# Two layers of convolution or mixing with top-2 routed low-rank experts

A Trainium2 kernel in raw Bass, and a series of changes to it. Each change is traced through the code, then its result is given.

The kernel works on 32 tiles of 128 rows by 1024 columns, with one instruction queue per engine in a single block. In layer 0 the tensor engine forms the convolution and base products in PSUM, and the vector engine picks two experts per row and computes a place for each. The pool queue scatters the listed rows to `hs_dram` by indirect DMA, and 80 listed tiles then pass through the expert products into `zs_dram`. Layer 1 gathers two rows per token, adds the stored `x1` tile, mixes, and adds base and expert products before the sync queue stores the output. The queues are ordered against each other by semaphores, and in the tile loops most wait counts are functions of the tile number.

## The inputs

The reference program's inputs, by name, type and shape:

~~~text
x: float32 [64, 64, 1024]
cond_128: float32 [64, 128]
fside_S_0: float32 [64]
L0_cond_weight: float32 [64, 16, 9]
L0_cond_c_weight: float32 [64, 128]
L0_ffn_base_w: float32 [1024, 1024]
L0_ffn_base_b: float32 [1024]
L0_ffn_A: float32 [64, 1024]
L0_ffn_B: float32 [16, 1024, 64]
L0_ffn_router_w: float32 [16, 1024]
L1_cond_W0: float32 [128, 128]
L1_cond_b0: float32 [128]
L1_cond_W1: float32 [128, 128]
L1_cond_b1: float32 [128]
L1_cond_W2: float32 [128, 8]
L1_cond_b2: float32 [8]
L1_cond_weight: float32 [8, 64, 64, 1]
L1_cond_bias_k: float32 [8, 64]
L1_ffn_base_W: float32 [1024, 1024]
L1_ffn_gate_W: float32 [28, 1024]
L1_ffn_lora_A: float32 [28, 8, 1024]
L1_ffn_lora_B: float32 [28, 1024, 8]
~~~

## The kernel

This version passes the check below. Parts that the changes do not touch are left out, as marked.

~~~python
from contextlib import ExitStack
import concourse.bass as bass
from concourse import mybir
F32 = mybir.dt.float32
F32R = mybir.dt.float32r
U32 = mybir.dt.uint32
I32 = mybir.dt.int32
ALU = mybir.AluOpType
ACT = mybir.ActivationFunctionType
AX = mybir.AxisListType
P = 128
NS, C, L = 64, 64, 1024
TILES = NS * C // P
HALF = 512
GROUPS, CI, TAPS, PAD = 4, 16, 9, 4
BLK = 8
NB = L // BLK
NG = 2 * GROUPS
KC = L // P
E0, R0 = 16, 64
AR = R0 + E0
E1, R1 = 28, 8
ER1 = E1 * R1
K1 = ER1 // 2
GC = E1 + ER1
MIX = 8
EPS = 1e-6
CAP = TILES * P + P
LISTED = 2 * TILES + E0
SCALE0, SCALE1 = 32.0 / 64.0, 16.0 / 8.0
LO = BLK - 1
SLOTS = 3 * BLK - 1
ROUTE0, ROUTE1 = 16, 10
B0, B1 = 3 * P, HALF
def base_columns(b, width):
    return slice(min(b * width, L), min((b + 1) * width, L))
SM0, SM1 = L - 2 * B0, 0
RK = 448
W0B = (B0, B0, SM0 + AR)
W1B = (B1, B1, GC)
PREP_A = 3 * KC
PREP = PREP_A + 2 * KC
def build(nc, x, cond, side, conv_w, ctx_w, w0, bias0, loraA0, loraB0, router, cW0, cb0, cW1, cb1,
          cW2, cb2, mix_w, mix_b, w1, gate, loraA1, loraB1, out):
    ctx = ExitStack()
    with ctx:
        def sem(name):
            return ctx.enter_context(nc.semaphore(name))
        def sb(stack, name, shape, dt=F32):
            return stack.enter_context(nc.sbuf_tensor(name, shape, dt))
        bank = [ctx.enter_context(nc.psum_tensor(n, [P, HALF], F32))
# ... lines 52 to 56 left out
        def scratch(name, shape):
            return nc.dram_tensor(name, shape, F32, kind="Internal").ap()
# ... lines 59 to 80 left out
        onehot = sb(ctx, "onehot", [P, 2, E0])
        before = sb(ctx, "before", [P, 2, E0])
        listed = sb(ctx, "listed", [P, 2, 2, R0])
        place = sb(ctx, "place", [P, 2], I32)
        placef = sb(ctx, "placef", [P, 2])
        rank = sb(ctx, "rank", [P, TILES, 2])
        chosen = sb(ctx, "chosen", [P, TILES, 2])
        odd = sb(ctx, "odd", [P, 2], U32)
        oddf = sb(ctx, "oddf", [P, 2])
        w22 = sb(ctx, "w22", [P, 2, 2])
        lg = sb(ctx, "lg", [P, 32])
        top8 = sb(ctx, "top8", [P, 8])
        idx = sb(ctx, "idx", [P, 8], U32)
        idxf = sb(ctx, "idxf", [P, 2])
        negm = sb(ctx, "negm", [P, 1])
        exsum = sb(ctx, "exsum", [P, 1])
        e12 = sb(ctx, "e12", [P, 2])
        e12sum = sb(ctx, "e12sum", [P, 1])
        den = sb(ctx, "den", [P, 1])
        rden = sb(ctx, "rden", [P, 1])
        w12 = sb(ctx, "w12", [P, 2])
        comb1 = sb(ctx, "comb1", [P, 32])
        ex = comb1
        comb2 = sb(ctx, "comb2", [P, 32])
        comb = sb(ctx, "comb", [P, 32])
        s0 = ExitStack()
        w0h, w0l = {}, {}
        for b in (2, 0, 1):
            w0h[b] = sb(s0, f"w0h{b}", [P, KC, W0B[b]], F32R)
            w0l[b] = sb(s0, f"w0l{b}", [P, KC, W0B[b]], F32R)
        pro = ExitStack()
        w0nat = sb(pro, "w0nat", [P, KC, L])
        arnat = sb(pro, "arnat", [AR, L])
        traw = sb(pro, "traw", [P, 2, BLK, C])
        taps = sb(pro, "taps", [CI, SLOTS, C])
        mixnat = sb(pro, "mixnat", [P, 4, 2, C])
        convnat = sb(pro, "convnat", [C, CI * TAPS])
        cnat = sb(pro, "cnat", [NS, P])
# ... lines 119 to 139 left out
        alias = ExitStack()
        x8 = sb(alias, "x8", [P, NG, NB + 1])
        alias.close()
        x8l = sb(s0b, "x8l", [P, NG, NB + 1], F32R)
        mid = sb(s0b, "mid", [P, L])
        bnat_stack = ExitStack()
        bnat = [sb(bnat_stack, f"bnat{j}", [P, BLK, 2, R0]) for j in range(2)]
        bnat_stack.close()
        bnat += [xb[j].ap().rearrange("p (j e r) -> p j e r", j=BLK, e=2) for j in range(2)]
        yh.append(sb(s0b, "yh1", [P, KC, P], F32R))
        yl.append(sb(s0b, "yl1", [P, KC, P], F32R))
        w1nat = sb(s0b, "w1nat", [64, HALF])
        odd_piece = ExitStack()
        lbnat = sb(odd_piece, "lbnat", [64, E1, R1])
        odd_piece.close()
        gnat = sb(s0b, "gnat", [E1, 96])
        lanat = sb(s0b, "lanat", [K1, 2, 64])
        stage = [sb(s0b, f"stage_{s}", [P, 508], F32R) for s in ("hi", "lo")]
        s0b.close()
        s1b = ExitStack()
        x1h = sb(s1b, "x1h", [P, L], F32R)
        x1l = sb(s1b, "x1l", [P, L], F32R)
        mixh = sb(s1b, "mixh", [P, P], F32R)
        mixl = sb(s1b, "mixl", [P, P], F32R)
        mprod = sb(s1b, "mprod", [P, MIX, C])
        msum = sb(s1b, "msum", [P, C])
        mbrow = sb(s1b, "mbrow", [P, 1])
        hx1 = sb(s1b, "hx1", [P, ER1])
        mid1 = sb(s1b, "mid1", [P, L])
        h1h = sb(s1b, "h1h", [K1, 2, P], F32R)
        h1l = sb(s1b, "h1l", [K1, 2, P], F32R)
# ... lines 171 to 233 left out
            s.y_lo = [sem(f"{tag}_y_lo{b}") for b in range(2)]
            s.route = sem(f"{tag}_route")
            s.exp = sem(f"{tag}_exp")
            if tag == "l1":
                s.hx = sem("l1_hx")
                s.hT_ps, s.hT_hi, s.hT_lo = sem("l1_hT_ps"), sem("l1_hT_hi"), sem("l1_hT_lo")
                s.z_ps = [sem(f"l1_z_ps{h}") for h in range(banks)]
            s.z_out = [sem(f"{tag}_z_out{h}") for h in range(banks)]
            return s
        a0, a1 = layer("l0", 3), layer("l1", 2)
        small_done = sem("small_done")
        base_done = [sem(f"base_done{b}") for b in range(3)]
        xr_in = [sem(f"xr_in{u}") for u in range(2)]
        ga_in = [sem(f"ga_in{u}") for u in range(2)]
        gpos_ready, ga_sum, x1_ready = sem("gpos_ready"), sem("ga_sum"), sem("x1_ready")
        carried = sem("carried")
        listed_ready, before_ready, rank_ps, place_ready, listed_out = (
            sem(n) for n in ("listed_ready", "before_ready", "rank_ps", "place_ready", "listed_out"))
        upper_ready, zeros_ready, count_ps, tab, pad_ready, pad_out, tab_ready, place1_ready = (
            sem(n) for n in ("upper_ready", "zeros_ready", "count_ps", "tab", "pad_ready", "pad_out", "tab_ready",
                             "place1_ready"))
        ht_in = [sem(f"ht_in{v}") for v in range(4)]
        zs_out = [sem(f"zs_out{v}") for v in range(4)]
        ht_ps, hh_ready, hl_ready, zt_ps, zt_act, zt_dve = (
            sem(n) for n in ("ht_ps", "hh_ready", "hl_ready", "zt_ps", "zt_act", "zt_dve"))
        x1_hi, x1_lo = sem("x1_hi"), sem("x1_lo")
        mbrow_ready = sem("mbrow_ready")
        mprod_done, msum_done, mix_hi, mix_lo, mix_zero = (sem(n) for n in ("mprod_done", "msum_done", "mix_hi", "mix_lo", "mix_zero"))
        w1_back = [sem(f"w1_back{b}") for b in range(3)]
        lb_in = sem("lb_in")
        out_stored = [sem(f"out_stored{u}") for u in range(2)]
# ... lines 265 to 275 left out
        lb_st = [d.rearrange("k p (i o) -> i p k o", o=64) for d in lb_dram]
        def row(ap, n):
            return ap.rearrange("(a n) -> a n", a=1).to_broadcast([n, ap.shape[0]])
        def pbank(q):
            return (tp[0], tp[1], cp[0], cp[1])[(q if q < PREP_A else q - PREP_A + 2) % 4]
        def prep_places(w, b):
            for q in range(PREP_A):
                n, k = divmod(q, KC)
                yield w[n][:, k, :], pbank(q)[:, 0:W0B[n]]
            for q in range(PREP_A, PREP):
                k, hj = divmod(q - PREP_A, 2)
                yield (b[:, k, :].rearrange("q (p j) -> q j p", j=BLK)[:, 4 * hj:4 * hj + 4, :],
                       pbank(q)[:, :].rearrange("q (j p) -> q j p", p=P))
        def exists(t):
            return not isinstance(t, int) or t < TILES
        def y_places(s, y, b):
            if s is a0:
                return (y[:, :, C * b:C * (b + 1)].rearrange("p j (g c) -> p g j c", c=CI),
                        tp[b][:, :].rearrange("p (g j c) -> p g j c", g=GROUPS, c=CI))
            return y[:, 4 * b:4 * b + 4, :], tp[b][:, :].rearrange("p (k r) -> p k r", r=P)
        block = ctx.enter_context(nc.Block())
        @block.sync
        def _(sp):
            def load_x(i, u):
                sp.dma_start(xin[u][:, :], x_t[2 * i + u]).then_inc(x_in[u], 16)
            def spread_x(t):
                sp.wait_ge(xd_ready, t + 1)
                for n in range(NG):
                    sp.dma_start(x8[:, n, :], xd[CI * n:CI * (n + 1), :, :]).then_inc(x8_in, 16)
            def load_w1(i, u):
                sp.dma_start(w1nat[:, :], w1_t[u, i]).then_inc(w1_in, 16)
                if u == 0:
                    with nc.allow_non_contiguous_dma(reason="rank-8 rows"):
                        sp.dma_start(lbnat[:, :, :], lb_t[i]).then_inc(w1_in, 32)
                else:
                    sp.dma_start(gnat[:, 0:64], gate_t[i]).then_inc(w1_in, 16)
                    sp.dma_start(lanat[:, :, :], la_t[i]).then_inc(w1_in, 16)
            def store_w1(i, u, t):
                for s, done in ((0, w1_hi), (1, w1_lo)):
                    sp.wait_ge(done, t + 1)
                    src = stage[s][:, :].bitcast(F32)
                    sp.dma_start(w1_st[s][u, i], src[:, 0:256].rearrange("p (k o) -> p k o", o=64))\
                      .then_inc(w1_stored, 16)
                    if u == 0:
                        sp.dma_start(lb_st[s][i], src[0:K1, 256:384].rearrange("p (k o) -> p k o", o=64))\
                          .then_inc(w1_stored, 16)
                    else:
                        sp.dma_start(g_st[s][i], src[0:64, 256:256 + GC]).then_inc(w1_stored, 16)
            def store_x1(i, u):
                for b in range(3):
                    sp.wait_ge(a0.z_out[b], 2 * i + u + 1)
                sp.dma_start(x1_t[2 * i + u], xb[u][:, :]).then_inc(x1_stored[u], 16)
# ... lines 328 to 340 left out
            sp.dma_start(w2[:, :], cW2).then_inc(mlp_in, 16)
            sp.dma_start(b2b[:, :], row(cb2, NS)).then_inc(mlp_in, 16)
            for s in range(2):
                sp.dma_start(mixbias[:, s, :], mix_b).then_inc(mlp_in, 16)
# ... lines 345 to 347 left out
            for j in range(KC):
# ... lines 349 to 352 left out
                if j == 1:
                    sp.dma_start(bias0b[:, :], row(bias0, P)).then_inc(bias0_in, 16)
                    load_x(0, 1)
                    load_w1(0, 0)
# ... lines 357 to 382 left out
            sp.wait_ge(att_ready, 1)
            sp.dma_start(att_dram.rearrange("s t k -> t s k"), att[:, :]).then_inc(att_stored, 16)
            sp.wait_ge(att_stored, 16)
            sp.wait_ge(a0.c_ps[1], TILES)
            for s in range(2):
                sp.dma_start(attb[64 * s:64 * (s + 1), :, :].rearrange("p t k -> p (t k)"),
                             row(att_dram[s].rearrange("t k -> (t k)"), 64)).then_inc(attb_in, 16)
            def load_back(b, s):
                src = g_dram[s] if b == 2 else w1_dram[s][:, base_columns(b, B1)]
                sp.dma_start((w1h, w1l)[s][b][:, :, :].bitcast(F32), src.rearrange("(k p) c -> p k c", p=P))\
                  .then_inc(w1_back[b], 16)
# ... lines 394 to 402 left out
            def load_ht(j, v):
                at = sp.value_load(tab_row[0:1, j, :], min_val=0, max_val=E0 * CAP // P - 1)
                sp.dma_start(ht[v][:, :], hs_t[at]).then_inc(ht_in[v], 16)
            def listed_out_and_in(i, v, more=True):
                j = 4 * i + v
                sp.wait_ge(zt_act, j + 1)
                sp.wait_ge(zt_dve, j + 1)
                sp.dma_start(zs_t[j], zt[v][:, :]).then_inc(zs_out[v], 16)
                if more:
                    load_ht(j + 4, v)
            sp.wait_ge(listed_out, 32 * TILES)
            sp.wait_ge(pad_out, 16 * E0)
            sp.wait_ge(tab_ready, 3)
            for v in range(4):
                load_ht(v, v)
            for v in range(4):
                listed_out_and_in(0, v)
            with sp.Fori(1, LISTED // 4 - 1) as i:
                for v in range(4):
                    listed_out_and_in(i, v)
            for v in range(4):
                listed_out_and_in(LISTED // 4 - 1, v, more=False)
            def load_xr(i, u):
                sp.dma_start(xr[u][:, :], x1_t[2 * i + u]).then_inc(xr_in[u], 16)
            sp.wait_ge(zt_ps, LISTED)
            for u in range(2):
                sp.wait_ge(x1_stored[u], 16 * (TILES // 2))
            load_xr(0, 0)
            load_back(1, 1)
            for dst, d in ((lbh, lb_dram[0]), (lbl, lb_dram[1])):
                sp.dma_start(dst[:, :, :].bitcast(F32), d.rearrange("k p o -> p k o")).then_inc(lb_in, 16)
            load_xr(0, 1)
            def step1(i, u, prefetch=True):
                t = 2 * i + u
                if prefetch:
                    sp.wait_ge(x1_ready, t + 1)
                    load_xr(i + 1, u)
                for b in range(2):
                    sp.wait_ge(a1.z_out[b], t + 1)
                sp.dma_start(out_t[t], xb[u][:, :]).then_inc(out_stored[u], 16)
            with sp.Fori(0, TILES // 2 - 1) as i:
                step1(i, 0)
                step1(i, 1)
            step1(n, 0, prefetch=False)
            step1(n, 1, prefetch=False)
            for u in range(2):
                sp.wait_ge(out_stored[u], 16 * (TILES // 2))
            for v in range(4):
                sp.wait_ge(zs_out[v], 16 * (LISTED // 4))
        @block.gpsimd
        def _(pool):
            nc.gpsimd.memset(ones[:, :], 1.0).then_inc(ones_ready, 1)
            nc.gpsimd.memset(ones_col[:, :], 1.0).then_inc(ones_ready, 1)
            nc.gpsimd.memset(ident[:, :], 0.0).then_inc(id_zero, 1)
            pool.wait_ge(id_zero, 1)
            nc.gpsimd.affine_select(out=ident[:, :], in_=ident[:, :], compare_op=ALU.not_equal, fill=1.0,
                                    base=0, pattern=[[-1, P]], channel_multiplier=1).then_inc(id_ready, 1)
            nc.gpsimd.memset(taps[:, :, :], 0.0).then_inc(taps_zero, 1)
            nc.gpsimd.memset(upper[:, :], 1.0).then_inc(upper_ready, 1)
            nc.gpsimd.memset(before[:, :, :], 0.0).then_inc(upper_ready, 1)
            pool.wait_ge(upper_ready, 2)
            nc.gpsimd.affine_select(out=upper[:, :], in_=upper[:, :], compare_op=ALU.is_gt, fill=0.0,
                                    base=0, pattern=[[1, P]], channel_multiplier=-1).then_inc(upper_ready, 1)
            nc.gpsimd.iota(iota[:, :], pattern=[[1, 32]], base=0, channel_multiplier=0,
                           allow_small_or_imprecise_dtypes=True).then_inc(iota_ready, 1)
            nc.gpsimd.memset(xd[:, 0:PAD, 0:1], 0.0).then_inc(pads_ready, 1)
            nc.gpsimd.memset(xd[:, PAD:BLK, NB:NB + 1], 0.0).then_inc(pads_ready, 1)
            for w in range(2):
                pool.wait_ge(th_ready, w + 1)
                nc.gpsimd.tensor_tensor(tl[:, w, :, :, :], traw[:, w, :, :].rearrange("p j (g c) -> p g j c", c=CI),
                                        th[:, w, :, :, :], ALU.subtract).then_inc(tl_ready, 1)
            pool.wait_ge(bias0_in, 16)
            pool.wait_ge(prep_ps, PREP)
            def residual(i, u, first=False):
                pool.wait_ge(x_in[u], 16 * (i + 1))
                if not first:
                    pool.wait_ge(x1_stored[u], 16 * i)
                nc.gpsimd.tensor_tensor(xb[u][:, :], xin[u][:, :], bias0b[:, :], ALU.add).then_inc(xb_ready, 1)
            def carry(semaphore, count, carries):
                pool.wait_ge(semaphore, count)
                if not isinstance(carries, int) or carries:
                    pool.wait_ge(carried, carries)
                nc.gpsimd.tensor_tensor(carrier[:, :], ones_col[:, :], ones_col[:, :], ALU.add).then_inc(carried, 1)
            def scatter(t):
                carry(place_ready, 2 * t + 2, t)
                for k in range(2):
                    nc.gpsimd.indirect_dma_start(hs_dram, bass.IndirectOffsetOnAxis(ap=place[:, k:k + 1], axis=0),
                                                 listed[:, k, :, :].rearrange("p a r -> p (a r)"), None)\
                      .then_inc(listed_out, 16)
            residual(0, 0, first=True)
            residual(0, 1, first=True)
            for u in range(2):
                scatter(u)
                residual(1, u)
            with pool.Fori(2, TILES // 2) as i:
                for u in range(2):
                    scatter(2 * i + u - 2)
                    residual(i, u)
            scatter(TILES - 2)
            scatter(TILES - 1)
            pool.wait_ge(base_done[1], TILES)
            pool.wait_ge(a0.y_lo[1], TILES)
            pool.wait_ge(w1_ps, TILES)
            nc.gpsimd.iota(pad_no[:, :], pattern=[[CAP, E0]], base=0, channel_multiplier=1,
                           allow_small_or_imprecise_dtypes=True).then_inc(zeros_ready, 1)
            nc.gpsimd.iota(tile_no[:, :], pattern=[[1, LISTED]], base=0, channel_multiplier=0,
                           allow_small_or_imprecise_dtypes=True).then_inc(zeros_ready, 1)
            nc.gpsimd.iota(pair_no[:, :], pattern=[[1, E0 // 2], [0, 2]], base=0, channel_multiplier=0,
                           allow_small_or_imprecise_dtypes=True).then_inc(zeros_ready, 1)
            nc.gpsimd.memset(zeros[:, :], 0.0).then_inc(zeros_ready, 1)
            pool.wait_ge(zeros_ready, 4)
            pool.wait_ge(pad_ready, E0)
            for e in range(E0):
                nc.gpsimd.indirect_dma_start(hs_dram, bass.IndirectOffsetOnAxis(ap=pad_at[e][:, 0:1], axis=0),
                                             zeros[:, :], None).then_inc(pad_out, 16)
            def gather(i, u, first=False):
                t = 2 * i + u
                if not first:
                    pool.wait_ge(x1_ready, t - 1)
                nc.gpsimd.tensor_copy(gpos[u][:, :], place1[:, t, :]).then_inc(gpos_ready, 1)
                carry(gpos_ready, t + 1, TILES + t)
                for k in range(2):
                    nc.gpsimd.indirect_dma_start(ga[u][:, k, :], None, zs_dram,
                                                 bass.IndirectOffsetOnAxis(ap=gpos[u][:, k:k + 1], axis=0))\
                      .then_inc(ga_in[u], 16)
            def sum_x1(i, u, first=False):
                t = 2 * i + u
                pool.wait_ge(ga_in[u], 32 * i + 32)
                nc.gpsimd.tensor_tensor(ga[u][:, 0, :], ga[u][:, 0, :], ga[u][:, 1, :], ALU.add).then_inc(ga_sum, 1)
                pool.wait_ge(ga_sum, t + 1)
                pool.wait_ge(xr_in[u], 16 * i + 16)
                if not first:
                    pool.wait_ge(a1.z_out[1], t - 1)
                    pool.wait_ge(a1.z_out[0], t - 1)
                nc.gpsimd.tensor_tensor(xin[u][:, :], ga[u][:, 0, :], xr[u][:, :], ALU.add).then_inc(x1_ready, 1)
            for v in range(4):
                pool.wait_ge(zs_out[v], 16 * (LISTED // 4))
            pool.wait_ge(zt_ps, LISTED)
            pool.wait_ge(place1_ready, 1)
            gather(0, 0, first=True)
            gather(0, 1, first=True)
# ... lines 544 to 556 left out
        def _(act):
            def copy(o, i_):
                return nc.scalar.activation(o, i_, ACT.Copy)
            act.dma_start(convnat[:, :], conv_w.rearrange("o c k -> o (c k)")).then_inc(conv_in, 16)
            act.dma_start(cnat[:, :], cond).then_inc(c_in, 16)
            act.dma_start(ctxnat[:, :], ctx_w).then_inc(ctxw_in, 16)
            act.dma_start(siderow[:, :], row(side, 1)).then_inc(side_in, 16)
            act.dma_start(arnat[0:R0, :], loraA0).then_inc(ar_in, 16)
            act.dma_start(arnat[R0:AR, :], router).then_inc(ar_in, 16)
            def blocks(i, u):
                act.wait_ge(x_in[u], 16 * i + 16)
                v = xin[u][:, :].rearrange("p (m j) -> p j m", j=BLK)
                copy(xd[:, PAD:BLK, 0:NB], v[:, 0:PAD, :])
                copy(xd[:, 0:PAD, 1:NB + 1], v[:, PAD:BLK, :]).then_inc(xd_ready, 1)
            def x8_high(t):
                act.wait_ge(x8_in, 128 * t + 128)
                copy(x8h[:, :, :], x8[:, :, :]).then_inc(x8_hi, 1)
            def y_high(s, t, b, y):
                act.wait_ge(s.y_ps[b], t + 1)
                copy(*y_places(s, yh[y], b)).then_inc(s.y_hi[b], 1)
            def exps(s, t):
# ... lines 578 to 581 left out
                else:
                    copy(ex[:, 0:1], negm[:, :]).then_inc(s.exp, 1)
                nc.scalar.activation(e12[:, :], top8[:, 0:2], ACT.Exp, bias=negm[:, :],
                                     accum_out=e12sum[:, :]).then_inc(s.exp, 1)
            high = list(prep_places(w0h, bh))
            def prep_high(first, end):
                for q in range(first, end):
                    act.wait_ge(prep_ps, q + 1)
                    copy(*high[q]).then_inc(prep_hi, 1)
            def hidden(j):
                act.wait_ge(hid_ps, j + 1)
                nc.scalar.activation(hid[j][:, :], z[0][:, NS * j:NS * (j + 1)], ACT.Gelu,
                                     bias=cbias[j][:, :]).then_inc(hid_ready, 1)
# ... lines 595 to 601 left out
            act.wait_ge(condT_ps, 2)
            copy(condT[:, :], prepp[:, 0:NS]).then_inc(condT_sb, 1)
            copy(ctxrep[:, :, :, :], prepp[:, NS:NS + C].rearrange("p (g c) -> p g c", c=CI).unsqueeze(2)
                 .to_broadcast([P, GROUPS, BLK, CI])).then_inc(rep_ready, 1)
# ... lines 606 to 626 left out
            def x1_high(i, u):
                act.wait_ge(x1_ready, 2 * i + u + 1)
                copy(x1h[:, :], xin[u][:, :]).then_inc(x1_hi, 1)
            def mix_high(t):
                act.wait_ge(msum_done, t + 1)
                for s in range(2):
                    q = slice(64 * s, 64 * (s + 1))
                    copy(mixh[q, q], msum[q, :]).then_inc(mix_hi, 1)
            def mixed_out(t):
                for b in range(2):
                    act.wait_ge(a1.c_ps[b], t + 1)
                    act.wait_ge(mbrow_ready, t + 1)
                    nc.scalar.activation(mid1[:, HALF * b:HALF * (b + 1)], cp[b][:, :], ACT.Identity,
                                         bias=mbrow[:, :]).then_inc(a1.c_out[b], 1)
            def w1_high(t, u, first=False):
# ... lines 642 to 645 left out
                if u == 0:
                    copy(stage[0][0:K1, 256:384], prepp[0:K1, 256:384]).then_inc(w1_hi, 1)
                else:
                    copy(stage[0][0:64, 256:256 + GC], prepp[0:64, 256:256 + GC]).then_inc(w1_hi, 1)
            def step0(i, u, first=False):
                t = 2 * i + u
# ... lines 652 to 678 left out
            def ht_high(j, v, first=False):
                act.wait_ge(ht_ps, j + 1)
                if not first:
                    act.wait_ge(zt_ps, j - 1)
                copy(hh[v % 2][:, :], tp[v % 2][:, 0:P]).then_inc(hh_ready, 1)
# ... lines 684 to 707 left out
            y_high(a1, 0, 1, 0)
            def step1(i, u, last=False):
                t = 2 * i + u
                if not last:
                    act.wait_ge(a1.c_ps[1], t + 1)
                    mix_high(t + 1)
                exps(a1, t)
                if not last:
                    x1_high(i + u, 1 - u)
                    mixed_out(t + 1)
                act.wait_ge(a1.hT_ps, t + 1)
                copy(h1h[:, :, :], prepp[0:K1, 0:2 * P].rearrange("p (k r) -> p k r", r=P)).then_inc(a1.hT_hi, 1)
                if not last:
                    y_high(a1, t + 1, 0, 0)
                    y_high(a1, t + 1, 1, 0)
# ... lines 723 to 728 left out
        def _(dve):
            V = nc.vector
            def x8_low(t):
                dve.wait_ge(x8_hi, t + 1)
                V.tensor_tensor(x8l[:, :, :], x8[:, :, :], x8h[:, :, :], ALU.subtract).then_inc(x8_lo, 1)
            def conv_out(t):
                for b in range(2):
                    dve.wait_ge(a0.c_ps[b], t + 1)
                    v = [a[:, :].rearrange("p (g s m) -> p g s m", g=2, s=2)
                         for a in (mid[:, HALF * b:HALF * (b + 1)], cp[b])]
                    V.tensor_tensor(v[0], v[1], cbT[:, t, 2 * b:2 * b + 2, :].unsqueeze(3)
                                    .to_broadcast([P, 2, 2, NB]), ALU.add).then_inc(a0.c_out[b], 1)
            def y_low(s, t, y):
                for b in range(2):
                    dve.wait_ge(s.y_hi[b], t + 1)
                    o, v = y_places(s, yl[y], b)
                    V.tensor_tensor(o, v, y_places(s, yh[y], b)[0], ALU.subtract).then_inc(s.y_lo[b], 1)
            def routing(s, t, projected, first, experts, scale):
                r, steps = s.route, ROUTE0 if s is a0 else ROUTE1
                def after(k):
                    dve.wait_ge(r, steps * t + k)
# ... lines 750 to 758 left out
                if s is a0:
                    V.tensor_scalar(den[:, :], exsum[:, :], EPS, e12sum[:, :], ALU.mult, ALU.add).then_inc(r, 1)
                else:
                    V.tensor_copy(den[:, :], e12sum[:, :]).then_inc(r, 1)
# ... lines 763 to 774 left out
            def list0(t, first=False):
                routing(a0, t, base_done[2], SM0 + R0, E0, SCALE0)
                r = a0.route
                def after(k):
                    dve.wait_ge(r, ROUTE0 * t + k)
# ... lines 780 to 784 left out
                V.tensor_copy(oddf[:, :], odd[:, :]).then_inc(r, 1)
                V.tensor_tensor(before[:, 1, :], before[:, 0, :], onehot[:, 0, :], ALU.add).then_inc(r, 1)
                after(14)
                V.tensor_tensor(w22[:, :, 1], w12[:, :], oddf[:, :], ALU.mult).then_inc(r, 1)
# ... lines 789 to 797 left out
            def rank0(t):
                dve.wait_ge(rank_ps, t + 1)
                counted = comb[:, 0:2 * E0].rearrange("p (k e) -> p k e", e=E0)
                V.tensor_tensor(counted, z[2][:, RK:RK + 2 * E0].rearrange("p (k e) -> p k e", e=E0),
                                onehot[:, :, :], ALU.mult).then_inc(before_ready, 1)
                V.tensor_tensor(before[:, 0, :], before[:, 1, :], onehot[:, 1, :], ALU.add).then_inc(before_ready, 1)
                dve.wait_ge(before_ready, 5 * t + 2)
                V.tensor_reduce(rank[:, t, :], counted, AX.X, ALU.add).then_inc(before_ready, 1)
                V.tensor_scalar(placef[:, :], idxf[:, :], float(CAP), None, ALU.mult).then_inc(before_ready, 1)
                dve.wait_ge(before_ready, 5 * t + 4)
                V.tensor_tensor(placef[:, :], placef[:, :], rank[:, t, :], ALU.add).then_inc(before_ready, 1)
                dve.wait_ge(before_ready, 5 * t + 5)
                V.tensor_copy(place[:, :], placef[:, :]).then_inc(place_ready, 1)
                V.tensor_copy(den[:, :], placef[:, 0:1]).then_inc(place_ready, 1)
            def spread1(t):
                routing(a1, t, small_done, SM1, E1, SCALE1)
                V.tensor_tensor(comb[:, 0:E1], comb1[:, 0:E1], comb2[:, 0:E1], ALU.add).then_inc(a1.hx, 1)
                dve.wait_ge(a1.hx, 2 * t + 1)
                V.tensor_tensor(hx1[:, :].rearrange("p (e r) -> p e r", r=R1),
                                z[2][:, SM1 + E1:SM1 + GC].rearrange("p (e r) -> p e r", r=R1),
                                comb[:, 0:E1].unsqueeze(2).to_broadcast([P, E1, R1]), ALU.mult).then_inc(a1.hx, 1)
            high, low = list(prep_places(w0h, bh)), list(prep_places(w0l, bl))
            def prep_low(first, end):
                for q in range(first, end):
                    dve.wait_ge(prep_hi, q + 1)
                    V.tensor_tensor(low[q][0], low[q][1], high[q][0], ALU.subtract).then_inc(prep_lo, 1)
# ... lines 824 to 830 left out
            dve.wait_ge(att_ps, 1)
            V.tensor_tensor(lg[0:NS, 0:MIX], prepp[0:NS, 256:256 + MIX], b2b[:, :], ALU.add).then_inc(att_max, 1)
            dve.wait_ge(att_max, 1)
            V.tensor_reduce(astat[:, 0:1], lg[0:NS, 0:MIX], AX.X, ALU.max).then_inc(att_max, 1)
# ... lines 835 to 844 left out
            def x1_low(u, t):
                dve.wait_ge(x1_hi, t + 1)
                V.tensor_tensor(x1l[:, :], xin[u][:, :], x1h[:, :], ALU.subtract).then_inc(x1_lo, 1)
            def mix(t):
                V.tensor_copy(mbrow[:, :], mbT[:, t, :]).then_inc(mbrow_ready, 1)
                V.tensor_tensor(mprod[:, :, :], mixT[:, :, :],
                                attb[:, t, :].unsqueeze(2).to_broadcast([P, MIX, C]), ALU.mult).then_inc(mprod_done, 1)
                dve.wait_ge(mprod_done, t + 1)
                V.tensor_reduce(msum[:, :], mprod[:, :, :].rearrange("p k o -> p o k"), AX.X, ALU.add)\
# ... lines 854 to 858 left out
            def w1_low(t, u):
# ... lines 860 to 863 left out
                else:
                    q, w = slice(0, 64), slice(256, 256 + GC)
                V.tensor_tensor(stage[1][q, w], prepp[q, w], stage[0][q, w], ALU.subtract).then_inc(w1_lo, 1)
            def step0(i, u, first=False):
                t = 2 * i + u
                def residual(b):
                    dve.wait_ge(base_done[b], t + 1)
                    w = base_columns(b, B0)
                    o = xb[u][:, w]
                    return V.tensor_tensor(o, z[b][:, 0:w.stop - w.start], o, ALU.add).then_inc(a0.z_out[b], 1)
                if first:
                    prep_low(PREP_A, PREP_A + 2)
                    dve.wait_ge(attT_ps, 1)
                    V.tensor_copy(attT[:, :], prepp[0:MIX, 320:320 + NS]).then_inc(attT_sb, 1)
                    prep_low(PREP_A + 2, PREP_A + 8)
                    dve.wait_ge(mb_ps, 1)
# ... lines 880 to 912 left out
            def done(op):
                step[0] += 1
                op.then_inc(tab, 1)
                dve.wait_ge(tab, step[0])
            def by_tile(a):
                return a.unsqueeze(1).to_broadcast([P, LISTED, E0])
            def by_expert(a, n=LISTED):
                return a.unsqueeze(2).to_broadcast([P, n, E0])
# ... lines 921 to 961 left out
            dve.wait_ge(mixT_ready, 1)
            dve.wait_ge(attb_in, 32)
            dve.wait_ge(mbT_ready, 2)
            for m in (mixh, mixl):
                V.memset(m[:, :].bitcast(U32), 0).then_inc(mix_zero, 1)
            dve.wait_ge(mix_zero, 2)
            def ht_low(j, v):
                dve.wait_ge(hh_ready, j + 1)
                V.tensor_tensor(hl[v % 2][:, :], tp[v % 2][:, 0:P], hh[v % 2][:, :], ALU.subtract).then_inc(hl_ready, 1)
# ... lines 971 to 989 left out
            y_low(a1, 0, 0)
            def step1(i, u, first=False, last=False):
                t = 2 * i + u
                if not last:
                    dve.wait_ge(a1.c_out[1], t + 1)
                    mix(t + 1)
                spread1(t)
                if not last:
                    x1_low(1 - u, t + 1)
                dve.wait_ge(a1.hT_hi, t + 1)
                V.tensor_tensor(h1l[:, :, :], prepp[0:K1, 0:2 * P].rearrange("p (k r) -> p k r", r=P),
                                h1h[:, :, :], ALU.subtract).then_inc(a1.hT_lo, 1)
                if not last:
                    y_low(a1, t + 1, 0)
                dve.wait_ge(x1_stored[u], 16 * (TILES // 2))
                if not first:
                    dve.wait_ge(out_stored[u], 16 * i)
                for b in range(2):
                    dve.wait_ge(a1.z_ps[b], t + 1)
                    w = base_columns(b, B1)
                    V.tensor_tensor(xb[u][:, w], z[b][:, 0:w.stop - w.start], xin[u][:, w], ALU.add)\
                        .then_inc(a1.z_out[b], 1)
# ... lines 1012 to 1019 left out
        def _(pe):
            T = nc.tensor
            def three(o, ah, al, wh, wl, start, stop, **kw):
                T.matmul(o, ah, wh, start=start, stop=False, **kw)
                T.matmul(o, al, wh, start=False, stop=False, **kw)
                return T.matmul(o, ah, wl, start=False, stop=stop, **kw)
            def over_y(b, y, wh, wl, stop=False):
                for k in range(KC):
                    mm = three(z[b][:, 0:wh[b].shape[2]], yh[y][:, k, :], yl[y][:, k, :], wh[b][:, k, :], wl[b][:, k, :],
                               k == 0, stop and k == KC - 1, skip_group_check=True)
                return mm
            def over_h(s, b, width, hh, hl, wh, wl):
                w = base_columns(b, width)
                for k in range(hh.shape[1]):
                    mm = three(z[b][:, 0:w.stop - w.start], hh[:, k, :], hl[:, k, :], wh[:, k, w], wl[:, k, w],
                               False, k == hh.shape[1] - 1, skip_group_check=True)
                mm.then_inc(s.z_ps[b], 1)
# ... lines 1037 to 1081 left out
            pe.wait_ge(c_in, 16)
            T.transpose(prepp[:, 0:NS], cnat[:, :], ident[0:NS, 0:NS]).then_inc(condT_ps, 1)
            pe.wait_ge(ctxw_in, 16)
            T.transpose(prepp[:, NS:NS + C], ctxnat[:, :], ident[0:C, 0:C]).then_inc(condT_ps, 1)
            turn_w0(8, 12)
            pe.wait_ge(condT_sb, 1)
# ... lines 1088 to 1108 left out
            pe.wait_ge(hid_ready, 2)
            T.matmul(prepp[0:NS, 256:256 + MIX], hid[1][:, :], w2[:, :], start=True, stop=True).then_inc(att_ps, 1)
            turn_w0(20, PREP_A)
            pe.wait_ge(tl_ready, 2)
# ... lines 1113 to 1122 left out
                    for j in range(4 * hj, 4 * hj + 4):
                        mm = T.transpose(pbank(q)[:, P * (j % 4):P * (j % 4) + P], bnat[k % 4][:, j, :, :].rearrange("p e r -> p (e r)"),
                                         ident[:, :])
                    mm.then_inc(prep_ps, 1)
            turn_b(0, 1)
            def w1_pieces(u):
                for k in range(4):
                    T.transpose(prepp[:, 64 * k:64 * (k + 1)], w1nat[:, P * k:P * (k + 1)], ident[0:64, 0:64])
                if u == 0:
                    for k in range(2):
                        e = E1 // 2
                        mm = T.transpose(prepp[0:K1, 256 + 64 * k:320 + 64 * k],
                                         lbnat[:, e * k:e * (k + 1), :].rearrange("p e r -> p (e r)"),
                                         ident[0:64, 0:64])
                else:
                    T.transpose(prepp[0:64, 256:256 + E1], gnat[:, 0:64], ident[0:E1, 0:E1])
                    for k in range(2):
                        c0 = 256 + E1 + K1 * k
                        mm = T.transpose(prepp[0:64, c0:c0 + K1], lanat[:, k, :], ident[0:K1, 0:K1])
                mm.then_inc(w1_ps, 1)
            def mixing(t):
                pe.wait_ge(x1_hi, t + 1)
                pe.wait_ge(x1_lo, t + 1)
                pe.wait_ge(mix_lo, 2 * t + 2)
                for b in range(2):
                    w = slice(HALF * b, HALF * (b + 1))
                    three(cp[b][:, :], mixh[:, :], mixl[:, :], x1h[:, w], x1l[:, w], True, True)\
                        .then_inc(a1.c_ps[b], 1)
            def turn_mixed(t):
                for b in range(2):
                    pe.wait_ge(a1.c_out[b], t + 1)
                    for k in range(4):
                        mm = T.transpose(tp[b][:, P * k:P * (k + 1)], mid1[:, P * (4 * b + k):P * (4 * b + k + 1)],
                                         ident[:, :])
                    mm.then_inc(a1.y_ps[b], 1)
            def step0(t, u, first=False):
# ... lines 1159 to 1164 left out
                else:
                    pe.wait_ge(a0.z_out[2], t)
                    pe.wait_ge(place_ready, 2 * t)
                over_y(2, u, w0h, w0l, stop=True).then_inc(base_done[2], 1)
                if first:
                    pe.wait_ge(att_ready, 1)
                    T.transpose(prepp[0:MIX, 320:320 + NS], att[:, :], ident[0:NS, 0:NS]).then_inc(attT_ps, 1)
                    turn_b(1, 4)
                    pe.wait_ge(attT_sb, 1)
                    T.matmul(prepp[:, 384:384 + NS], mixbias[:, :, :].rearrange("p s c -> p (s c)"), attT[:, :],
                             start=True, stop=True).then_inc(mb_ps, 1)
                    pe.wait_ge(mbT_ready, 2)
                pe.wait_ge(w1_in, 48 * t + 48)
                if not first:
                    pe.wait_ge(w1_lo, t)
# ... lines 1180 to 1205 left out
            for t in range(TILES - 4, TILES):
                step0(t, t % 2)
            pe.wait_ge(place_ready, 2 * TILES)
            T.matmul(z[2][:, RK:RK + E0], every_row, before[:, 0, :], start=True, stop=True).then_inc(count_ps, 1)
            def turn_ht(i, v, first=False):
                j = 4 * i + v
                pe.wait_ge(ht_in[v], 16 * i + 16)
                if not first:
                    pe.wait_ge(hl_ready, j - 1)
                T.transpose(tp[v % 2][:, 0:P], ht[v][:, :], ident[:, :]).then_inc(ht_ps, 1)
            def listed_products(i, v, first=False, last=False):
                j = 4 * i + v
# ... lines 1218 to 1244 left out
            turn_mixed(0)
            def step1(t, first=False, last=False):
                for b in range(2):
                    pe.wait_ge(a1.y_hi[b], t + 1)
                    pe.wait_ge(a1.y_lo[b], t + 1)
                if first:
                    pe.wait_ge(a0.z_out[2], TILES)
                    pe.wait_ge(w1_back[2], 32)
                over_y(2, 0, w1h, w1l, stop=True).then_inc(small_done, 1)
                if first:
                    pe.wait_ge(a0.z_out[0], TILES)
                    pe.wait_ge(w1_back[0], 32)
                else:
                    pe.wait_ge(a1.z_out[0], t)
                over_y(0, 0, w1h, w1l)
                if not last:
                    mixing(t + 1)
                pe.wait_ge(a1.hx, 2 * t + 2)
                for k in range(2):
                    mm = T.transpose(prepp[0:K1, P * k:P * (k + 1)], hx1[:, K1 * k:K1 * (k + 1)], ident[:, :])
                mm.then_inc(a1.hT_ps, 1)
                if first:
                    pe.wait_ge(a0.z_out[1], TILES)
                    pe.wait_ge(w1_back[1], 32)
                else:
                    pe.wait_ge(a1.z_out[1], t)
                over_y(1, 0, w1h, w1l)
                if not last:
                    turn_mixed(t + 1)
                if first:
                    pe.wait_ge(lb_in, 32)
                pe.wait_ge(a1.hT_lo, t + 1)
                for b in range(2):
                    over_h(a1, b, B1, h1h, h1l, lbh, lbl)
# ... lines 1279 to 1282 left out
_INS = ['x', 'cond_128', 'fside_S_0', 'L0_cond_weight', 'L0_cond_c_weight', 'L0_ffn_base_w', 'L0_ffn_base_b',
# ... lines 1284 to 1286 left out
def kernel(**inputs):
# ... lines 1288 to 1293 left out
    for name in _INS:
        a = _np.ascontiguousarray(inputs[name])
        arrays[f"in_{name}_dram"] = a
        args.append(nc.dram_tensor(f"in_{name}_dram", a.shape, _mybir.dt.from_np(a.dtype), kind="ExternalInput").ap())
    args.append(nc.dram_tensor("out_0_dram", (NS, C, L), F32, kind="ExternalOutput").ap())
# ... lines 1299 to 1302 left out
~~~

## The check

Each version is built for the chip and then run in the instruction-level simulator with its race detector on. The run must end, and the outputs must be finite and agree with the reference within bounds. A version can fail by a data race (a PSUM bank conflict among them), a semaphore race, a deadlock, NaN or inf, wrong values, a read of memory that it has not written, or a refusal by the build. The simulator fills memory that was never written with NaN and refuses most reads of bytes that still belong to an earlier tile.

## Change 1, to the kernel above

~~~diff
--- before.py
+++ after.py
@@ -246,7 +246,6 @@
         xr_in = [sem(f"xr_in{u}") for u in range(2)]
         ga_in = [sem(f"ga_in{u}") for u in range(2)]
         gpos_ready, ga_sum, x1_ready = sem("gpos_ready"), sem("ga_sum"), sem("x1_ready")
-        carried = sem("carried")
         listed_ready, before_ready, rank_ps, place_ready, listed_out = (
             sem(n) for n in ("listed_ready", "before_ready", "rank_ps", "place_ready", "listed_out"))
         upper_ready, zeros_ready, count_ps, tab, pad_ready, pad_out, tab_ready, place1_ready = (
@@ -442,6 +441,8 @@
                 sp.dma_start(out_t[t], xb[u][:, :]).then_inc(out_stored[u], 16)
             with sp.Fori(0, TILES // 2 - 1) as i:
                 step1(i, 0)
+            with sp.Fori(0, TILES // 2 - 1) as i:
+                step1(i, 0)
                 step1(i, 1)
             step1(n, 0, prefetch=False)
             step1(n, 1, prefetch=False)
@@ -478,23 +479,16 @@
                 if not first:
                     pool.wait_ge(x1_stored[u], 16 * i)
                 nc.gpsimd.tensor_tensor(xb[u][:, :], xin[u][:, :], bias0b[:, :], ALU.add).then_inc(xb_ready, 1)
-            def carry(semaphore, count, carries):
-                pool.wait_ge(semaphore, count)
-                if not isinstance(carries, int) or carries:
-                    pool.wait_ge(carried, carries)
-                nc.gpsimd.tensor_tensor(carrier[:, :], ones_col[:, :], ones_col[:, :], ALU.add).then_inc(carried, 1)
             def scatter(t):
-                carry(place_ready, 2 * t + 2, t)
+                pool.wait_ge(place_ready, 2 * t + 2)
+                nc.gpsimd.tensor_tensor(carrier[:, :], ones_col[:, :], ones_col[:, :], ALU.add)
                 for k in range(2):
                     nc.gpsimd.indirect_dma_start(hs_dram, bass.IndirectOffsetOnAxis(ap=place[:, k:k + 1], axis=0),
                                                  listed[:, k, :, :].rearrange("p a r -> p (a r)"), None)\
                       .then_inc(listed_out, 16)
             residual(0, 0, first=True)
             residual(0, 1, first=True)
-            for u in range(2):
-                scatter(u)
-                residual(1, u)
-            with pool.Fori(2, TILES // 2) as i:
+            with pool.Fori(1, TILES // 2) as i:
                 for u in range(2):
                     scatter(2 * i + u - 2)
                     residual(i, u)
@@ -520,7 +514,8 @@
                 if not first:
                     pool.wait_ge(x1_ready, t - 1)
                 nc.gpsimd.tensor_copy(gpos[u][:, :], place1[:, t, :]).then_inc(gpos_ready, 1)
-                carry(gpos_ready, t + 1, TILES + t)
+                pool.wait_ge(gpos_ready, t + 1)
+                nc.gpsimd.tensor_tensor(carrier[:, :], ones_col[:, :], ones_col[:, :], ALU.add)
                 for k in range(2):
                     nc.gpsimd.indirect_dma_start(ga[u][:, k, :], None, zs_dram,
                                                  bass.IndirectOffsetOnAxis(ap=gpos[u][:, k:k + 1], axis=0))\
~~~

The change removes `carried` and the `carry` helper, folds the first two scatters into the pool loop, and adds a sync loop that runs `step1(i, 0)` alone before the existing one. Two things are to be checked: whether successive writes of `carrier` are ordered without `carried`, and whether the two sync loops issue `load_xr` for both halves in the order that the `xr_in` waits in `sum_x1` require.

`scatter` writes `carrier` with a `tensor_tensor` that no longer has a `.then_inc`. In the first pass of `pool.Fori(1, TILES // 2)` the order is `scatter(0)`, `residual(1, 0)`, `scatter(1)`. The waits between the two additions are `x_in[0]` at 32, `x1_stored[0]` at 16 and `place_ready` at 4, raised by a load, a store and the copies in `rank0`. None reports that the first addition has finished. So the second write of `carrier` is unordered against the first: a data race. On a chip each core rewrites its own 16 partitions in turn with the same sum, so only the simulator's rule is broken.

The added sync loop holds a second fault. It loads only `xr[0]`, so `xr_in[1]` stays at 16. `sum_x1(1, 1)` waits for 32, ACT's `x1_high(1, 1)` for `x1_ready` at 4, the DVE's `x1_low(1, 3)` for `x1_hi` at 4, and the sync queue for `a1.z_out` at 3, which the DVE raises afterwards. The circle closes in layer 1; the pool passes its scatters before any gather.

Verdict: it fails with a data race.

Result: the version failed with a data race.

~~~text
RaceCondition: Single-core race (core 0)
WRITE(carrier) without proper synchronization with prior op WRITE(carrier) which is Pool instruction #21, but this WRITE is only synchronized with Pool instructions through #20.
Prior Instruction I-773 :  PL TensorTensor wait:S[place_ready]>=R[Pool_tmp_770] out=[dt.float32@carrier_set:[[1, 128], [1, 1]]] in=[dt.float32@ones_col_set:[[1, 128], [1, 1]], dt.float32@ones_col_set:[[1, 128], [1, 1]]] op=AluOpType.add 
Current Instruction I-796 :  PL TensorTensor wait:S[place_ready]>=R[Pool_tmp_793] out=[dt.float32@carrier_set:[[1, 128], [1, 1]]] in=[dt.float32@ones_col_set:[[1, 128], [1, 1]], dt.float32@ones_col_set:[[1, 128], [1, 1]]] op=AluOpType.add 
~~~

## Change 2, to the kernel above

~~~diff
--- before.py
+++ after.py
@@ -491,10 +491,7 @@
                       .then_inc(listed_out, 16)
             residual(0, 0, first=True)
             residual(0, 1, first=True)
-            for u in range(2):
-                scatter(u)
-                residual(1, u)
-            with pool.Fori(2, TILES // 2) as i:
+            with pool.Fori(1, TILES // 2) as i:
                 for u in range(2):
                     scatter(2 * i + u - 2)
                     residual(i, u)
~~~

The change drops the unrolled pass over `scatter(u)` and `residual(1, u)` and starts the pool's loop at 1 instead of 2, so that the loop runs those calls. Two things are to be checked: whether `carry` waits for the right count of `carried` when its tile number is a loop expression starting at 0, and whether `residual` at `i` equal to 1 waits for the same `x_in` and `x1_stored` counts.

`scatter(t)` passes `t` to `carry` as `carries`. In the loop `t` is the expression `2 * i + u - 2`, so `not isinstance(carries, int)` is true and a wait is emitted even where its value is 0. At `i` = 1 and `u` = 0 that wait asks for `carried` at 0, which always holds. At `u` = 1 it asks for 1, which the single earlier addition supplies. `place_ready` is awaited at 2 and then 4, two increments per tile from `rank0`. The loop runs `i` = 1 to 15 and covers tiles 0 to 29; the two calls after it cover 30 and 31. That makes 32 additions, and `gather` starts at `TILES + t` = 32.

`residual(i, u)` at `i` = 1 has `first=False`, so it waits for `x_in[u]` at 16 * 2 = 32 and `x1_stored[u]` at 16, the counts that the unrolled `residual(1, u)` used. The sequence is `scatter(0)`, `residual(1, 0)`, `scatter(1)`, `residual(1, 1)`, just as the unrolled lines issued it. With 64 scatter DMAs `listed_out` reaches 1024, equal to `32 * TILES`.

Verdict: it passes the check.

Result: the version passed the check.

## Change 3, on top of change 2

~~~diff
--- before.py
+++ after.py
@@ -246,7 +246,6 @@
         xr_in = [sem(f"xr_in{u}") for u in range(2)]
         ga_in = [sem(f"ga_in{u}") for u in range(2)]
         gpos_ready, ga_sum, x1_ready = sem("gpos_ready"), sem("ga_sum"), sem("x1_ready")
-        carried = sem("carried")
         listed_ready, before_ready, rank_ps, place_ready, listed_out = (
             sem(n) for n in ("listed_ready", "before_ready", "rank_ps", "place_ready", "listed_out"))
         upper_ready, zeros_ready, count_ps, tab, pad_ready, pad_out, tab_ready, place1_ready = (
@@ -478,13 +477,9 @@
                 if not first:
                     pool.wait_ge(x1_stored[u], 16 * i)
                 nc.gpsimd.tensor_tensor(xb[u][:, :], xin[u][:, :], bias0b[:, :], ALU.add).then_inc(xb_ready, 1)
-            def carry(semaphore, count, carries):
-                pool.wait_ge(semaphore, count)
-                if not isinstance(carries, int) or carries:
-                    pool.wait_ge(carried, carries)
-                nc.gpsimd.tensor_tensor(carrier[:, :], ones_col[:, :], ones_col[:, :], ALU.add).then_inc(carried, 1)
             def scatter(t):
-                carry(place_ready, 2 * t + 2, t)
+                pool.wait_ge(place_ready, 2 * t + 2)
+                nc.gpsimd.tensor_tensor(carrier[:, :], ones_col[:, :], ones_col[:, :], ALU.add)
                 for k in range(2):
                     nc.gpsimd.indirect_dma_start(hs_dram, bass.IndirectOffsetOnAxis(ap=place[:, k:k + 1], axis=0),
                                                  listed[:, k, :, :].rearrange("p a r -> p (a r)"), None)\
@@ -517,7 +512,8 @@
                 if not first:
                     pool.wait_ge(x1_ready, t - 1)
                 nc.gpsimd.tensor_copy(gpos[u][:, :], place1[:, t, :]).then_inc(gpos_ready, 1)
-                carry(gpos_ready, t + 1, TILES + t)
+                pool.wait_ge(gpos_ready, t + 1)
+                nc.gpsimd.tensor_tensor(carrier[:, :], ones_col[:, :], ones_col[:, :], ALU.add)
                 for k in range(2):
                     nc.gpsimd.indirect_dma_start(ga[u][:, k, :], None, zs_dram,
                                                  bass.IndirectOffsetOnAxis(ap=gpos[u][:, k:k + 1], axis=0))\
~~~

The change removes the semaphore `carried` and the helper `carry`, leaving in `scatter` and `gather` a direct wait followed by an addition into `carrier` that signals nothing. Two things are to be checked: whether the indirect DMAs read `place` and `gpos` only after `place_ready` and `gpos_ready` reach their counts, and whether successive writes of `carrier` are ordered without a semaphore between them.

In `scatter(t)` the queue waits for `place_ready` at `2 * t + 2` before the two indirect DMAs. `rank0` raises it twice per tile, by the copy into `place` and by the copy into `den`, so the count covers tile `t`. In `gather` the copy into `gpos[u]` raises `gpos_ready` once per tile, and the wait at `t + 1` stands ahead of the DMAs. Both index reads stay ordered.

`carrier` is written by every `scatter`, and the addition now raises no semaphore. At `i` = 1 the pool issues the addition of `scatter(0)`, then `residual(1, 0)`, then the addition of `scatter(1)`. The waits between them are `x_in[0]` at 32, `x1_stored[0]` at 16 and `place_ready` at 4, which come from a load, a store and the DVE; the first addition feeds none of them.

The GPSIMD page of the Trainium skill says program order on Pool is no barrier between the Q7 cores and asks for a wait on the producer's semaphore where a Pool instruction reads partitions that a different core wrote in the one before; it does not speak of two writes by the same core, as here. The first addition feeds none of the waits between them, so the two writes of `carrier` are a data race. On a chip each core writes its own 16 partitions in turn with the same sum, so only the simulator's rule is broken.

Verdict: it fails with a data race.

Result: the version failed with a data race.

~~~text
RaceCondition: Single-core race (core 0)
WRITE(carrier) without proper synchronization with prior op WRITE(carrier) which is Pool instruction #21, but this WRITE is only synchronized with Pool instructions through #20.
Prior Instruction I-745 :  PL TensorTensor wait:S[place_ready]>=R[Pool_tmp_742] out=[dt.float32@carrier_set:[[1, 128], [1, 1]]] in=[dt.float32@ones_col_set:[[1, 128], [1, 1]], dt.float32@ones_col_set:[[1, 128], [1, 1]]] op=AluOpType.add 
Current Instruction I-768 :  PL TensorTensor wait:S[place_ready]>=R[Pool_tmp_765] out=[dt.float32@carrier_set:[[1, 128], [1, 1]]] in=[dt.float32@ones_col_set:[[1, 128], [1, 1]], dt.float32@ones_col_set:[[1, 128], [1, 1]]] op=AluOpType.add 
~~~
